# A change to a kernel

A Trainium2 kernel in raw Bass. Each change is traced through the code before it is run; then its result is given, and at the end why.

## The inputs

From the reference program:

~~~python
kernel_name = 'mk_flamingo_gated_d1_seqx_r8_0d9f3b'
~~~

The reference program's inputs, by name, type and shape:

~~~text
x: float32 [16, 64, 256]
ctx_2048: float32 [16, 64, 256]
g_xattn: float32 [1]
g_ffn: float32 [1]
L0_xattn_wq: float32 [256, 2048]
L0_xattn_wk: float32 [256, 512]
L0_xattn_wv: float32 [256, 512]
L0_xattn_wo: float32 [2048, 256]
L0_xattn_wk_ctx: float32 [256, 512]
L0_xattn_wv_ctx: float32 [256, 512]
L0_xattn_q_norm_w: float32 [128]
L0_xattn_k_norm_w: float32 [128]
L0_ffn_gate_w: float32 [256, 768]
L0_ffn_up_w: float32 [256, 768]
L0_ffn_down_w: float32 [768, 256]
L0_ffn_gate_scale: float32 [768]
L0_ffn_up_scale: float32 [768]
L0_ffn_down_scale: float32 [256]
~~~

## The kernel

This version passes the check below. Parts that the changes do not touch are left out, as marked.

~~~python
import math
from contextlib import ExitStack
import numpy as np
import concourse.bass as bass
from concourse import mybir
BATCHES, LEN, HID = 16, 64, 256
HEADS, GROUPS, DIM = 16, 4, 128
FF = 768
P = 128
TILES = BATCHES // 2
STEPS = TILES * GROUPS
HPG = HEADS // GROUPS
GW = HPG * DIM
KC = HID // P
FC = FF // P
HALF = DIM // 2
LN_EPS = 1e-5
RMS_EPS = 1e-6
MASKED = -1e30
FF_IN_SCALE = 64.0
E4M3_MIN_NORMAL = 2.0 ** -6
E4M3_ROUNDER = 1.5 * 2.0 ** 20
E4M3_OVERFLOW = 2.0 ** 120 / 460.0 * 256.0
EXPONENT_BITS = 0x7F800000
C_COS, C_SIN, C_MASK, C_ID, C_ALL = 0, DIM, 2 * DIM, 2 * DIM + LEN, 2 * DIM + LEN + P
S_KW, S_GATES, S_GATE, S_UP, S_ALL = 0, 1, 3, 3 + FC, 3 + 2 * FC
KV_KINDS = ("k_ctx", "k_self", "v_ctx", "v_self")
CHUNKS = [("kv", 0), ("kv", 1), ("q", 0), ("kv", 2), ("kv", 3), ("q", 1), ("q", 2), ("q", 3),
          ("gate", 0), ("gate", 1), ("up", 0), ("up", 1),
          ("o", 0), ("o", 1), ("o", 2), ("o", 3), ("down", 0), ("down", 1)]
FF_CHUNKS = [c for c in CHUNKS if c[0] in ("gate", "up", "down")]
WIDE = 4
NATIVE_TILES = {"kv": (3, 3, 3, 3), "q": (2, 2, 2, 2), "o": (3, 3, 2, 2)}
SPLIT_AT = {5: [("q", 0)], 6: [("q", 1), ("kv", 0)], 8: [("q", 2), ("kv", 1)], 9: [("q", 3), ("kv", 2)], 10: [("kv", 3)],
            11: [("o", 2)], 12: [("o", 3)], 13: [("o", 0)], 14: [("o", 1)]}
HIGH_PART_AT = {3: ("q", 0), 4: ("q", 1), 5: ("kv", 0), 6: ("q", 2), 7: ("kv", 1), 8: ("q", 3), 9: ("kv", 2), 10: ("kv", 3),
                11: ("o", 2), 12: ("o", 3), 13: ("o", 0), 14: ("o", 1)}
SPLIT_ORDER = [c for at in sorted(SPLIT_AT) for c in SPLIT_AT[at]]
ROUND_AT = {0: 0, 1: 1, 2: 2, 3: 3, 4: 4, 7: 5}
NAN_AT = 4
TOKENS_SPLIT_FROM = min(NATIVE_TILES["kv"][1::2] + NATIVE_TILES["q"])
TOKENS_RAW_UNTIL = max(NATIVE_TILES["kv"][1::2] + NATIVE_TILES["q"])
CTX_SPLIT_FROM = min(NATIVE_TILES["kv"][0::2])
FF_LATE = {4 * t + 6 + n: (t, piece) for t in range(TILES) for n, piece in enumerate((0, 1, 2, None))}
ROTATE_FIRST = tuple(k for k in range(12, STEPS) if k % GROUPS in (3, 0))
SHORT_OF_VECTOR = (3, STEPS + 1)
SCALE_DOWN_AT = {STEPS - 2 - FC + c: c for c in range(FC)}
LAST_STEP = STEPS + 7
WARM_MATMULS, WARM_COLS, KEEP_WARM = 11, 384, 4
MASK_COPIED_FROM, MASK_COPIED_UNTIL = 12, STEPS - GROUPS
def native(kind, i, t):
    return t < NATIVE_TILES[kind][i]
def mask_copied(s):
    return MASK_COPIED_FROM <= s < MASK_COPIED_UNTIL
def native_output(s):
    return native("o", s % GROUPS, s // GROUPS)
def outputs_split(s):
    return sum(not native_output(i) for i in range(s + 1))
def outputs_raw(s):
    return sum(native_output(i) for i in range(s + 1))
def build(nc, x, ctx_in, wq, wk, wv, wo, wk_ctx, wv_ctx,
# ... lines 62 to 64 left out
    ALU, ACT, AX = mybir.AluOpType, mybir.ActivationFunctionType, mybir.AxisListType
    with ExitStack() as stack:
        def sb(name, shape, dt=f32):
            return stack.enter_context(nc.sbuf_tensor(name, shape, dt))
        def bank(name):
            return stack.enter_context(nc.psum_tensor(name, [P, 512], f32))
        def sem(name):
            return stack.enter_context(nc.semaphore(name))
# ... lines 73 to 90 left out
        with nc.sbuf_tensor("kv_raw", [P, 4, KC, GW], f32) as kv_raw, \
                nc.sbuf_tensor("q_raw", [P, GROUPS, KC, GW], f32) as q_raw, \
                nc.sbuf_tensor("o_raw", [P, GROUPS, HPG, HID], f32) as o_raw:
# ... lines 94 to 113 left out
        q_sin = sb("q_sin", [P, HPG, DIM])
        qt = sb("qt", [P, 2, HPG, LEN])
        k_cos = sb("k_cos", [P, HPG, DIM])
        k_sin = sb("k_sin", [P, HPG, DIM])
# ... lines 118 to 149 left out
        down_y = fuse[:, :, :].rearrange("p a n -> p (a n)")
        ps_t, ps_q, ps_s, ps_o, ps_f, ps_k, ps_y, ps_p = (
            bank(n) for n in ("ps_transposed", "ps_q", "ps_scores", "ps_attn", "ps_ff", "ps_kv", "ps_y", "ps_probs"))
        UP_BANK = (ps_o, ps_p, ps_y)
# ... lines 154 to 159 left out
        mask_cleared, mask_filled, mask_set = sem("mask_cleared"), sem("mask_filled"), sem("mask_set")
# ... lines 161 to 186 left out
        down_made, down_scaled, result_ready = sem("down_made"), sem("down_scaled"), sem("result_ready")
        q_made, q_squared, q_cos_ready, q_sin_ready, q_rot_ready, ssq_moved, q_scale_ready, q_turned, qt_ready = (
            sem(n) for n in ("q_made", "q_squared", "q_cos_ready", "q_sin_ready", "q_rot_ready", "ssq_moved",
                             "q_scale_ready", "q_turned", "qt_ready"))
        scores_made, max_ready, bias_ready, exp_ready, inv_ready, probs_ready, probs_turned, pt_ready = (
            sem(n) for n in ("scores_made", "max_ready", "bias_ready", "exp_ready", "inv_ready", "probs_ready",
                             "probs_turned", "pt_ready"))
        attn_made, ot_raw_ready, ot_hi_ready, ot_lo_ready, y_made = (
            sem(n) for n in ("attn_made", "ot_raw_ready", "ot_hi_ready", "ot_lo_ready", "y_made"))
        def step(u, k):
            return u * (2 * GROUPS) + k
        def tile(u, m):
            return u * 2 + m
        def is_step(u, k):
            return not isinstance(u, int) or 0 <= step(u, k) < STEPS
        def is_tile(u, m):
            return not isinstance(u, int) or 0 <= tile(u, m) < TILES
        def run_steps(eng, one_step):
            for k in range(LAST_STEP):
                one_step(0, k)
        def at_step(u, k):
            return step(u, k) if isinstance(u, int) else None
        def kv_bank(u, m, j):
            return (ps_k, ps_f, ps_o, ps_p)[j] if first_tile(u, m) else ps_k
        def ff_bank(u, m, piece):
            if tile(u, m) == TILES - 2 and piece == 2:
                return ps_q
            return {0: ps_f, 1: ps_k, 2: ps_s, None: ps_q}[piece] if last_tile(u, m) else ps_f
        def projects_late(u, k):
            return isinstance(u, int) and (step(u, k) < 2 * GROUPS or step(u, k) >= STEPS - GROUPS)
        def tanh_part(u, m, piece):
            if last_tile(u, m) and piece:
                return probs[:, 2 * piece - 2:2 * piece, :]
            return tanh_g[:, :, :]
        def fuse_part(u, m, piece):
            if last_tile(u, m) and piece:
                return k_cos[:, 2 * piece - 2:2 * piece, :]
            return fuse[:, :, :]
        def first_tile(u, m):
            return isinstance(u, int) and tile(u, m) == 0
        def last_tile(u, m):
            return isinstance(u, int) and tile(u, m) == TILES - 1
        def four(ap):
            return ap[:, :].rearrange("p (h d) -> p h d", h=4)
        def rotated(ap):
            return ap.rearrange("p h (f j) -> p h f j", f=2)[:, :, ::-1, :]
        def halves(ap):
            return ap.rearrange("p h (f j) -> p h f j", f=2)
        def over_heads(row):
            return row.unsqueeze(1).broadcast_to([P, HPG, DIM])
        def staged(n):
            return stage[:, FF_CHUNKS.index(CHUNKS[n]), :]
        def raw_chunk(kind, i):
            return raw[kind][:, i].rearrange("p c n -> p (c n)")
        def tokens_split(t):
            return t - TOKENS_SPLIT_FROM + 1
        def context_split(t):
            return t - CTX_SPLIT_FROM + 1
        def x_tile(u, m):
            return x_sb[:, tile(u, m), :]
# ... lines 247 to 254 left out
            def load_chunk(n):
                kind, i = CHUNKS[n]
                if kind == "kv":
                    sp.dma_start(raw_chunk(kind, i), kv_parts[i]).then_inc(chunk_in[n], 16)
                elif kind == "q":
                    sp.dma_start(raw_chunk(kind, i), wq[i]).then_inc(chunk_in[n], 16)
                elif kind == "o":
                    sp.dma_start(raw_chunk(kind, i), wo[i]).then_inc(chunk_in[n], 16)
                else:
                    sp.dma_start(staged(n), ff_parts[kind][i]).then_inc(chunk_in[n], 16)
            def load_context(t):
                if t >= 2:
                    if native("kv", 0, t - 2):
                        sp.wait_ge(kv_made["k_ctx"], t - 1)
                    if native("kv", 2, t - 2):
                        sp.wait_ge(kv_made["v_ctx"], t - 1)
                    if t - 2 >= CTX_SPLIT_FROM:
                        sp.wait_ge(ctx_lo_ready, context_split(t - 2))
                sp.dma_start(ctx_t[:, t % 2, :, :].rearrange("p c n -> p (c n)"), ctx_cols[:, t, :])\
                  .then_inc(ctx_in_sem[t % 2], 16)
            def store_tile(t):
                sp.wait_ge(result_ready, t + 1)
                sp.dma_start(out_rows[:, t, :], x_sb[:, t, :]).then_inc(out_done, 16)
# ... lines 278 to 305 left out
        def _(pe):
            def high_passes(dst, lhs, rhs):
                for i in range(KC):
                    for b in range(2):
                        nc.tensor.matmul(dst, lhs(0, i), rhs(b, i), start=(i == 0 and b == 0), stop=False)
            def low_passes(dst, lhs, rhs):
                for i in range(KC):
                    last = nc.tensor.matmul(dst, lhs(1, i), rhs(0, i), start=False, stop=(i == KC - 1))
                return last
            def one_pass(dst, lhs, weights):
                for i in range(KC):
                    last = nc.tensor.matmul(dst, lhs(i), weights[:, i, :], start=(i == 0), stop=(i == KC - 1))
                return last
            def weights_ready(kind, i, t):
                if t == 0:
                    pe.wait_ge(chunk_in[CHUNKS.index((kind, i))], 16)
                if t == NATIVE_TILES[kind][i]:
                    pe.wait_ge(w_lo_ready, SPLIT_ORDER.index((kind, i)) + 1)
            def turn(dst, srcs):
                for i, src in enumerate(srcs):
                    last = nc.tensor.matmul(dst[:, i * P:(i + 1) * P], src, ident, start=True, stop=True,
                                            is_transpose=True)
                return last
# ... lines 329 to 346 left out
            def output_low(u, k):
                if is_step(u, k - 2) and not native_output(k - 2):
                    s0, g0 = k - 2, (k - 2) % GROUPS
                    pe.wait_ge(ot_lo_ready, outputs_split(s0))
                    for h in range(HPG):
                        last = nc.tensor.matmul(ps_y[:, 0:HID], ot_lo[:, h, :], w_o[0][:, g0, h, :], start=False,
                                                stop=(g0 == GROUPS - 1 and h == HPG - 1))
                    last.then_inc(y_made, 1)
            def output_projection(u, k):
                output_high(u, k)
                output_low(u, k)
            def turn_context_keys(u, k):
                m, j = divmod(k, GROUPS)
                if j == 1 and is_tile(u, m + 1):
                    pe.wait_ge(kc_ready, tile(u, m + 1) + 1)
                    turn(ps_t, [kn[:, h, :] for h in range(GROUPS)]).then_inc(kc_turned, 1)
            def warm_up():
                pe.wait_ge(ones_set, 1)
                for i in range(WARM_MATMULS):
                    nc.tensor.matmul(ps_y[:, 0:WARM_COLS], ones_bf[:, 0:P], ones_bf[:, :], start=(i == 0),
                                     stop=(i == WARM_MATMULS - 1))
            def first_projections():
                pe.wait_ge(xn_ready, 1)
                pe.wait_ge(ident_in, 16)
                turn(ps_t, [xn[:, i * P:(i + 1) * P] for i in range(KC)]).then_inc(xc_turned, 1)
                for i in range(KEEP_WARM):
                    nc.tensor.matmul(ps_y[:, 0:2 * P], ones_bf[:, 0:P], ones_bf[:, 0:2 * P], start=(i == 0),
# ... lines 374 to 378 left out
                pe.wait_ge(kc_ready, 1)
                turn(ps_t, [kn_first[:, h, :] for h in range(GROUPS)]).then_inc(kc_turned, 1)
                keys_values(0, -2)
                pe.wait_ge(ks_ready, 1)
                pe.wait_ge(kc_stored, 1)
                turn(ps_t, [kn[:, h, :] for h in range(GROUPS)]).then_inc(ks_turned, 1)
                pe.wait_ge(q_rot_ready, 1)
                turn(ps_y, [q_rot[:, h, :] for h in range(HPG)]).then_inc(q_turned, 1)
                pe.wait_ge(q_squared, 1)
                weights_ready("q", 1, 0)
                one_pass(ps_q[:, :], lambda i: xt_raw[:, 0, i, :], q_raw[:, 1]).then_inc(q_made, 1)
            def spread_nan(u, k):
                if at_step(u, k) == NAN_AT:
                    pe.wait_ge(bad_ready, 1)
                    pe.wait_ge(ones_set, 1)
                    for i in range(WIDE):
                        last = nc.tensor.matmul(ps_f[:, 0:1], ones_bf[:, 0:P], ff_bad[:, i:i + 1], start=(i == 0),
                                                stop=(i == WIDE - 1))
                    last.then_inc(nan_spread, 1)
            def feed_last(piece, bank_f):
                def pass_of(w, bank, a):
                    for i in range(2):
                        for kc in range(KC):
                            c = 2 * piece + i
                            last = nc.tensor.matmul(bank[:, i * P:(i + 1) * P], w_ff[:, w, kc, c * P:(c + 1) * P],
                                                    x2t[a][:, (TILES - 1) % 2, kc, :], start=(a == 0 and i == 0 and kc == 0),
                                                    stop=(a == 1 and kc == KC - 1), skip_group_check=True)
                    return last
# ... lines 407 to 493 left out
                    high_passes(kv_bank(u, m + 1, j)[:, :], tokens, weights)
                    if kind.endswith("self"):
                        pe.wait_ge(xt_lo_ready, tokens_split(t1))
                    else:
                        pe.wait_ge(ctx_lo_ready, context_split(t1))
                    low_passes(kv_bank(u, m + 1, j)[:, :], tokens, weights).then_inc(kv_made[kind], 1)
            def one_step(u, k):
                m, j = divmod(k, GROUPS)
                par, nxt = m % 2, (m + 1) % 2
                if is_step(u, k) and at_step(u, k) not in (0, STEPS - 1):
                    pe.wait_ge(q_rot_ready, step(u, k) + 1)
                    if j == 1 and is_tile(u, m + 1):
                        if tile(u, m + 1) >= TOKENS_SPLIT_FROM:
                            pe.wait_ge(xt_lo_ready, tokens_split(tile(u, m + 1)))
                        else:
                            pe.wait_ge(xt_raw_ready, tile(u, m + 1) + 1)
                    if j == 2 and is_tile(u, m + 1):
                        pe.wait_ge(kc_stored, tile(u, m + 1) + 1)
                    if j == 3 and is_tile(u, m - 1):
                        pe.wait_ge(x2_lo_ready, tile(u, m - 1) + 1)
                    if j == 0:
                        pe.wait_ge(ks_stored, tile(u, m) + 1)
                    turn(ps_t, [q_rot[:, h, :] for h in range(HPG)]).then_inc(q_turned, 1)
                if is_step(u, k + 1) and at_step(u, k) != 0:
                    g1 = (k + 1) % GROUPS
                    p1 = ((k + 1) // GROUPS) % 2
                    if is_step(u, k):
                        pe.wait_ge(q_sin_ready, step(u, k) + 1)
                        pe.wait_ge(q_squared, step(u, k) + 1)
                    q_tile = tile(u, (k + 1) // GROUPS)
                    is_native = native("q", g1, q_tile)
                    weights_ready("q", g1, q_tile)
                    if is_native:
                        pe.wait_ge(xt_raw_ready, q_tile + 1)
                        one_pass(ps_q[:, :], lambda i: xt_raw[:, p1, i, :], q_raw[:, g1]).then_inc(q_made, 1)
                    else:
                        tokens, weights = (lambda a, i: xt[a][:, p1, i, :]), (lambda b, i: w_q[b][:, g1, i, :])
                        pe.wait_ge(xt_hi_ready, tokens_split(q_tile))
                        high_passes(ps_q[:, :], tokens, weights)
                        pe.wait_ge(xt_lo_ready, tokens_split(q_tile))
                        low_passes(ps_q[:, :], tokens, weights).then_inc(q_made, 1)
                if not projects_late(u, k):
                    output_projection(u, k)
                if is_step(u, k):
                    pe.wait_ge(qt_ready, step(u, k) + 1)
                if j == 0 and is_tile(u, m + 1):
                    if at_step(u, k) == 0:
                        pe.wait_ge(ks_stored, 1)
                    pe.wait_ge(xn_ready, tile(u, m + 1) + 1)
                    turn(ps_t, [xn[:, i * P:(i + 1) * P] for i in range(KC)]).then_inc(xc_turned, 1)
                if j == 2 and is_tile(u, m - 1) and at_step(u, k) != STEPS - 2:
                    pe.wait_ge(x2_ready, tile(u, m - 1) + 1)
                    turn(ps_t, [x2n[:, i * P:(i + 1) * P] for i in range(KC)]).then_inc(x2_turned, 1)
                if j == 3 and is_tile(u, m + 1):
                    pe.wait_ge(ks_ready, tile(u, m + 1) + 1)
                    turn(ps_t, [kn[:, h, :] for h in range(GROUPS)]).then_inc(ks_turned, 1)
                if is_step(u, k):
                    if j == 0:
                        pe.wait_ge(ks_stored, tile(u, m) + 1)
                    if isinstance(u, int) and step(u, k) == 0:
                        pe.wait_ge(tables_ready, 6)
                    scores = four(ps_s)
                    if mask_copied(step(u, k)):
                        pe.wait_ge(mask_set, step(u, k) - MASK_COPIED_FROM + 1)
                    for r in range(0 if mask_copied(step(u, k)) else 2):
                        rows = slice(r * LEN, (r + 1) * LEN)
                        nc.tensor.matmul(scores[rows, :, rows], ident_bf[:, rows],
                                         mask[:, :].unsqueeze(1).broadcast_to([P, HPG, LEN]),
                                         start=True, stop=False, skip_group_check=True)
                    for h in range(HPG):
                        for r in range(2):
                            last = nc.tensor.matmul(scores[r * LEN:(r + 1) * LEN, h, :], qt[:, r, h, :],
                                                    kt[:, par, j, 2 * r:2 * r + 2, :],
                                                    start=False, stop=(h == HPG - 1), skip_group_check=True)
                    last.then_inc(scores_made, 1)
                if at_step(u, k) == STEPS - 2:
                    pe.wait_ge(x2_ready, TILES - 1)
                    turn(ps_t, [x2n[:, i * P:(i + 1) * P] for i in range(KC)]).then_inc(x2_turned, 1)
                if at_step(u, k) == 0:
                    keys_values(0, -1)
                if at_step(u, k) == STEPS:
                    feed_forward(u, FF_LATE.get(k))
                if is_step(u, k - 1):
                    if at_step(u, k) == 1:
                        pe.wait_ge(vs_ready, 1)
                    pe.wait_ge(probs_ready, step(u, k - 1) + 1)
                    turn(ps_p, [probs[:, i, :] for i in range(4)]).then_inc(probs_turned, 1)
                if projects_late(u, k):
                    output_high(u, k)
                    if at_step(u, k) != STEPS:
                        output_low(u, k)
                if at_step(u, k) == STEPS - 2:
                    feed_forward(u, FF_LATE[k])
                    pe.wait_ge(q_rot_ready, STEPS)
                    pe.wait_ge(x2_lo_ready, TILES - 1)
                    turn(ps_t, [q_rot[:, h, :] for h in range(HPG)]).then_inc(q_turned, 1)
                spread_nan(u, k)
                if j in (0, 3) and at_step(u, k) != STEPS:
# ... lines 592 to 615 left out
        def _(act):
            def high_part(u, k):
                if at_step(u, k) in HIGH_PART_AT:
                    kind, i = HIGH_PART_AT[step(u, k)]
                    act.wait_ge(chunk_in[CHUNKS.index((kind, i))], 16)
                    nc.scalar.activation(split[kind][0][:, i].rearrange("p c n -> p (c n)"), raw_chunk(kind, i), ACT.Copy)\
                        .then_inc(w_hi_ready, 1)
            def convert_weights(i):
                kind, c = FF_CHUNKS[i]
                act.wait_ge(quant_ready, i + 1)
                nc.scalar.activation(w_ff[:, ("gate", "up").index(kind), c, :], staged(CHUNKS.index(FF_CHUNKS[i])),
                                     ACT.Copy).then_inc(quant_done, 1)
            def square_heads(src, dst):
                for h in range(HPG):
                    last = nc.scalar.activation(squares[:, h, :], src[:, h * DIM:(h + 1) * DIM], ACT.Square,
                                                accum_out=dst[:, h:h + 1])
                return last
            def fuse_high(u, slot):
                ff_m, piece = slot or (None, None)
                if piece is not None and not last_tile(u, ff_m):
                    act.wait_ge(fuse_ready, tile(u, ff_m) * 3 + piece + 1)
                    nc.scalar.activation(fuse_hi[:, 2 * piece:2 * piece + 2, :], fuse_part(u, ff_m, piece), ACT.Copy)\
                        .then_inc(fuse_hi_ready, 1)
# ... lines 639 to 683 left out
            def one_step(u, k):
# ... lines 685 to 698 left out
                if is_step(u, k) and at_step(u, k) not in (0, STEPS - 1):
                    act.wait_ge(q_turned, step(u, k) + 1)
                    nc.scalar.activation(qt[:, :, :, :], ps_t[:, :].rearrange("p (h r l) -> p r h l", h=HPG, r=2),
                                         ACT.Copy).then_inc(qt_ready, 1)
                if is_step(u, k) and mask_copied(step(u, k)) and j == 2:
                    act.wait_ge(exp_ready, step(u, k))
                    act.wait_ge(mask_filled, 1)
                    nc.scalar.activation(four(ps_s), mask_all[:, :].unsqueeze(1).broadcast_to([P, HPG, P]), ACT.Copy)\
# ... lines 707 to 731 left out
                if j == 0 and is_tile(u, m + 1):
                    act.wait_ge(xc_turned, tile(u, m + 1) + 1)
                    if tile(u, m + 1) < TOKENS_RAW_UNTIL:
                        nc.scalar.activation(xt_raw[:, nxt, :, :].rearrange("p c n -> p (c n)"), ps_t[:, 0:HID], ACT.Copy)\
                            .then_inc(xt_raw_ready, 1)
                    if tile(u, m + 1) >= TOKENS_SPLIT_FROM:
                        nc.scalar.activation(xt[0][:, nxt, 0:KC, :].rearrange("p c n -> p (c n)"), ps_t[:, 0:HID], ACT.Copy)\
                            .then_inc(xt_hi_ready, 1)
                if j == 2 and is_tile(u, m - 1):
                    act.wait_ge(x2_turned, tile(u, m - 1) + 1)
                    nc.scalar.activation(x2t[0][:, (m - 1) % 2, :, :].rearrange("p c n -> p (c n)"), ps_t[:, 0:HID], ACT.Copy)\
                        .then_inc(x2_hi_ready, 1)
                if j == 3 and is_tile(u, m + 1):
                    act.wait_ge(ks_turned, tile(u, m + 1) + 1)
                    nc.scalar.activation(kt[:, nxt, :, 0:4:3, :],
                                         ps_t[:, :].rearrange("p (g c m) -> p g c m", g=GROUPS, c=2), ACT.Copy)\
                        .then_inc(ks_stored, 1)
                if is_step(u, k - 1):
# ... lines 750 to 759 left out
                if j == 1 and is_tile(u, m + 1):
                    act.wait_ge(kc_turned, tile(u, m + 1) + 1)
                    nc.scalar.activation(kt[:, nxt, :, 2:0:-1, :],
                                         ps_t[:, :].rearrange("p (g c m) -> p g c m", g=GROUPS, c=2), ACT.Copy,
                                         scale=k_w_col).then_inc(kc_stored, 1)
                if is_step(u, k):
                    act.wait_ge(bias_ready, step(u, k) + 1)
                    for i in range(4):
                        last = nc.scalar.activation(probs[:, i, :], ps_s[:, i * P:(i + 1) * P], ACT.Exp,
                                                    bias=exp_bias[:, i:i + 1], scale=q_scale[:, k % 2, i:i + 1],
                                                    accum_out=row_sum[:, i:i + 1])
                    last.then_inc(exp_ready, 1)
                if at_step(u, k) == STEPS - 1:
                    fuse_high(u, FF_LATE[k - 1])
# ... lines 774 to 781 left out
            def first_keys():
                act.wait_ge(xc_turned, 1)
                nc.scalar.activation(xt_raw[:, 0, :, :].rearrange("p c n -> p (c n)"), ps_t[:, 0:HID], ACT.Copy)\
                    .then_inc(xt_raw_ready, 1)
                act.wait_ge(kv_made["k_ctx"], 1)
# ... lines 787 to 793 left out
                nc.scalar.activation(kt[:, 0, :, 2:0:-1, :],
                                     ps_t[:, :].rearrange("p (g c m) -> p g c m", g=GROUPS, c=2), ACT.Copy,
                                     scale=k_w_col).then_inc(kc_stored, 1)
                nc.scalar.activation(tanh_gates[:, :], gates, ACT.Tanh).then_inc(gates_ready, 1)
# ... lines 798 to 801 left out
                nc.scalar.activation(kt[:, 0, :, 0:4:3, :],
                                     ps_t[:, :].rearrange("p (g c m) -> p g c m", g=GROUPS, c=2), ACT.Copy)\
                    .then_inc(ks_stored, 1)
                act.wait_ge(q_turned, 1)
                nc.scalar.activation(qt[:, :, :, :], ps_y[:, :].rearrange("p (h r l) -> p r h l", h=HPG, r=2),
                                     ACT.Copy).then_inc(qt_ready, 1)
                copy_values(0, -1)
            first_keys()
            run_steps(act, one_step)
        @block.vector
        def _(dve):
            def as_f32(ap):
                return ap.bitcast(f32)
# ... lines 815 to 842 left out
            def round_weights(i):
                n = CHUNKS.index(FF_CHUNKS[i])
                kind, c = FF_CHUNKS[i]
                dve.wait_ge(quant_sum, i + 1)
                nc.vector.tensor_tensor(staged(n), staged(n), quant_m[:, :], ALU.subtract)\
                    .then_inc(quant_diff if kind == "down" else quant_ready, 1)
# ... lines 849 to 863 left out
            def rope_table(n):
                dve.wait_ge(const_in, 16)
                dve.wait_ge(rows_in, 16)
                col = C_COS if n % 2 == 0 else C_SIN
                nc.vector.tensor_tensor(rope[:, n, :], const[:, col:col + DIM], rope[:, n, :], ALU.mult)\
                    .then_inc(tables_ready, 1)
            def mask_tables():
                nc.vector.tensor_copy(mask[:, :], const[:, C_MASK:C_MASK + LEN]).then_inc(tables_ready, 1)
                dve.wait_ge(ident_in, 16)
                nc.vector.tensor_copy(ident_bf[:, :], ident).then_inc(tables_ready, 1)
            def set_mask(s):
                if s == MASK_COPIED_FROM:
                    dve.wait_ge(mask_filled, 1)
                dve.wait_ge(exp_ready, s)
                nc.vector.tensor_copy(four(ps_s), mask_all[:, :].unsqueeze(1).broadcast_to([P, HPG, P])).then_inc(mask_set, 1)
            def scales():
                dve.wait_ge(small_in, 16)
                nc.vector.tensor_scalar(tanh_scale[:, :], small[:, S_GATE:S_GATE + FC], 0.5 / FF_IN_SCALE, None, ALU.mult)\
                    .then_inc(scales_ready, 1)
                nc.vector.scalar_tensor_tensor(fuse_scale[:, :], small[:, S_GATE:S_GATE + FC], 0.5 / FF_IN_SCALE ** 2,
                                               small[:, S_UP:S_UP + FC], ALU.mult, ALU.mult).then_inc(scales_ready, 1)
            def down_row_scale():
                dve.wait_ge(gates_ready, 1)
                dve.wait_ge(down_rows_in, 16)
                dve.wait_ge(nan_spread, 1)
                nc.vector.tensor_scalar(down_rows[:, :], down_rows[:, :], tanh_gates[:, 1:2], ps_f[:, 0:1],
                                        ALU.mult, ALU.add).then_inc(scales_ready, 1)
            def scale_down_weights(c):
                if c == 0:
                    dve.wait_ge(quant_done, WIDE + 2)
                    dve.wait_ge(scales_ready, 3)
                nc.vector.scalar_tensor_tensor(w_last[:, c, :], w_down[:, c, :].bitcast(f32), fuse_scale[:, c:c + 1],
                                               down_rows[:, :], ALU.mult, ALU.mult).then_inc(down_weighted, 1)
            def rotate_queries(u, k):
                m, j = divmod(k, GROUPS)
                par, nxt = m % 2, (m + 1) % 2
                if is_step(u, k + 1):
# ... lines 901 to 904 left out
                    if is_step(u, k):
                        dve.wait_ge(q_turned, step(u, k) + 1)
                    nc.vector.tensor_tensor(q_rot[:, :, :], four(ps_q), over_heads(rope[:, 0, :]), ALU.mult)\
                        .then_inc(q_cos_ready, 1)
# ... lines 909 to 918 left out
                    dve.wait_ge(tanh_ready, count)
                    gated = tanh_part(u, ff_m, piece)
                    nc.vector.scalar_tensor_tensor(gated.rearrange("p a n -> p (a n)"),
                                                   gated.rearrange("p a n -> p (a n)"), 1.0,
                                                   ff_bank(u, ff_m, piece)[:, 0:2 * P], ALU.add, ALU.mult).then_inc(gated_ready, 1)
                    dve.wait_ge(gated_ready, count)
                    if piece > 0 and not last_tile(u, ff_m):
                        dve.wait_ge(fuse_lo_ready, count - 1)
                    elif piece == 0 and is_tile(u, ff_m - 1):
                        dve.wait_ge(result_ready, tile(u, ff_m))
                    if last_tile(u, ff_m):
                        dve.wait_ge(ff_made, count)
                        nc.vector.tensor_tensor(fuse_part(u, ff_m, piece).rearrange("p a n -> p (a n)"),
                                                gated.rearrange("p a n -> p (a n)"), UP_BANK[piece][:, 0:2 * P], ALU.mult)\
                            .then_inc(fuse_ready, 1)
                        return
                    for i in range(2):
                        c = 2 * piece + i
                        last = nc.vector.scalar_tensor_tensor(fuse_part(u, ff_m, piece)[:, i, :], gated[:, i, :],
                                                              fuse_scale[:, c:c + 1],
                                                              ff_bank(u, ff_m, piece)[:, (2 + i) * P:(3 + i) * P],
                                                              ALU.mult, ALU.mult)
                    last.then_inc(fuse_ready, 1)
                if piece is None:
                    dve.wait_ge(down_made, tile(u, ff_m) + 1)
                    if not last_tile(u, ff_m):
                        dve.wait_ge(fuse_lo_ready, tile(u, ff_m) * 3 + 3)
                    if last_tile(u, ff_m):
                        nc.vector.tensor_tensor(x_tile(u, ff_m), ff_bank(u, ff_m, piece)[:, 0:HID], x_tile(u, ff_m), ALU.add)\
                            .then_inc(result_ready, 1)
                        return
                    nc.vector.tensor_tensor(down_y, ff_bank(u, ff_m, piece)[:, 0:HID], down_rows[:, :], ALU.mult)\
                        .then_inc(down_scaled, 1)
            def attention_low(u, k):
                if is_step(u, k - 2) and not native_output(step(u, k - 2)):
                    dve.wait_ge(ot_hi_ready, outputs_split(step(u, k - 2)))
                    if k - 2 == STEPS - 1:
                        dve.wait_ge(y_made, STEPS - 1)
                    nc.vector.tensor_tensor(ot_lo[:, :, :].rearrange("p h (r l) -> p r h l", r=2),
                                            ps_o[:, :].rearrange("p (r h l) -> p r h l", r=2, h=HPG),
                                            as_f32(ot_hi[:, :, :]).rearrange("p h (r l) -> p r h l", r=2), ALU.subtract)\
                        .then_inc(ot_lo_ready, 1)
            def one_step(u, k):
                m, j = divmod(k, GROUPS)
                par, nxt = m % 2, (m + 1) % 2
                if at_step(u, k) == STEPS - 1:
                    dve.wait_ge(q_turned, STEPS)
                    nc.vector.tensor_copy(qt[:, :, :, :], ps_t[:, :].rearrange("p (h r l) -> p r h l", h=HPG, r=2))\
                        .then_inc(qt_ready, 1)
                if at_step(u, k) not in SHORT_OF_VECTOR:
                    attention_low(u, k)
                if j == 2 and is_tile(u, m - 1) and at_step(u, k) != GROUPS + 2:
                    dve.wait_ge(x2_inv_ready, tile(u, m - 1) + 1)
                    if is_tile(u, m + 1):
                        dve.wait_ge(xc_turned, tile(u, m + 1) + 1)
                    nc.vector.tensor_scalar(x2n[:, :], x_tile(u, m - 1), x2_mean[:, 0:1], x2_inv[:, 0:1],
                                            ALU.subtract, ALU.mult).then_inc(x2_ready, 1)
                if is_step(u, k) and mask_copied(step(u, k)) and j != 2:
                    set_mask(step(u, k))
                if at_step(u, k) in ROTATE_FIRST:
                    rotate_queries(u, k)
                if j == 3 and is_tile(u, m + 2) and at_step(u, k) != 3:
                    dve.wait_ge(ln_inv_ready, tile(u, m + 2) + 1)
                    if is_tile(u, m + 1):
                        dve.wait_ge(xc_turned, tile(u, m + 1) + 1)
                    if is_tile(u, m - 1):
                        dve.wait_ge(x2_turned, tile(u, m - 1) + 1)
                    nc.vector.tensor_scalar(xn[:, :], x_tile(u, m + 2), ln_mean[:, 0:1], ln_inv[:, 0:1],
                                            ALU.subtract, ALU.mult).then_inc(xn_ready, 1)
                if j == 1 and is_tile(u, m + 1):
                    t1 = tile(u, m + 1)
                    dve.wait_ge(kc_squared, t1 + 1)
                    if is_tile(u, m):
                        dve.wait_ge(ks_inv_ready, t1)
                    nc.vector.tensor_scalar(k_var[:, :], k_ssq[:, :], 1.0 / DIM, RMS_EPS, ALU.mult, ALU.add)\
                        .then_inc(kc_var_ready, 1)
                if at_step(u, k) != STEPS - 1:
                    gate_and_fuse(u, FF_LATE.get(k - 1))
                if j == 2 and is_tile(u, m + 1):
                    t1 = tile(u, m + 1)
                    dve.wait_ge(kv_made["k_self"], t1 + 1)
                    dve.wait_ge(kc_turned, t1 + 1)
                    nc.vector.tensor_tensor(k_cos[:, :, :], four(kv_bank(u, m + 1, 1)), over_heads(rope[:, 2, :]), ALU.mult)
                    nc.vector.tensor_tensor(halves(k_sin[:, :, :]), rotated(four(kv_bank(u, m + 1, 1))),
                                            halves(over_heads(rope[:, 3, :])), ALU.mult).then_inc(ks_roped, 1)
                if at_step(u, k) == 1:
                    out_of_range(ROUND_AT[0])
                if j == 1 and is_tile(u, m + 1):
                    dve.wait_ge(kc_inv_ready, tile(u, m + 1) + 1)
                    if is_tile(u, m):
                        dve.wait_ge(ks_turned, tile(u, m) + 1)
                    nc.vector.tensor_tensor(kn[:, :, :], four(kv_bank(u, m + 1, 0)),
                                            k_inv[:, :].unsqueeze(2).broadcast_to([P, HPG, DIM]), ALU.mult).then_inc(kc_ready, 1)
                if at_step(u, k) not in ROTATE_FIRST and at_step(u, k) != 0:
                    rotate_queries(u, k)
                if j == 2 and is_tile(u, m - 1):
                    dve.wait_ge(x2_hi_ready, tile(u, m - 1) + 1)
                    nc.vector.tensor_tensor(x2t[1][:, (m - 1) % 2, :, :].rearrange("p c n -> p (c n)"), ps_t[:, 0:HID],
                                            x2t[0][:, (m - 1) % 2, :, :].rearrange("p c n -> p (c n)"),
                                            ALU.subtract).then_inc(x2_lo_ready, 1)
# ... lines 1019 to 1031 left out
                if j == 0 and is_tile(u, m + 1) and tile(u, m + 1) >= TOKENS_SPLIT_FROM:
                    dve.wait_ge(xt_hi_ready, tokens_split(tile(u, m + 1)))
                    nc.vector.tensor_tensor(xt[1][:, nxt, 0:KC, :].rearrange("p c n -> p (c n)"), ps_t[:, 0:HID],
                                            as_f32(xt[0][:, nxt, 0:KC, :].rearrange("p c n -> p (c n)")), ALU.subtract)\
                        .then_inc(xt_lo_ready, 1)
# ... lines 1037 to 1047 left out
                    nc.vector.tensor_scalar(xn[:, :], x_tile(u, m + 2), ln_mean[:, 0:1], ln_inv[:, 0:1],
                                            ALU.subtract, ALU.mult).then_inc(xn_ready, 1)
                if j == 2 and is_tile(u, m + 2):
                    ln_count = tile(u, m + 2) + 1
                    if isinstance(u, int) and tile(u, m + 2) == 2:
                        dve.wait_ge(x_in, 16)
                    nc.vector.bn_stats(ln_stats[:, :], x_tile(u, m + 2)).then_inc(ln_counted, 1)
                    dve.wait_ge(ln_counted, ln_count)
                if j == 1 and is_tile(u, m - 1):
                    count = tile(u, m - 1) + 1
                    dve.wait_ge(y_made, step(u, k - 2) + 1)
                    nc.vector.scalar_tensor_tensor(x_tile(u, m - 1), ps_y[:, 0:HID], tanh_gates[:, 0:1], x_tile(u, m - 1),
                                                   ALU.mult, ALU.add).then_inc(x1_ready, 1)
                    dve.wait_ge(x1_ready, count)
                    nc.vector.bn_stats(x2_stats[:, :], x_tile(u, m - 1)).then_inc(x2_counted, 1)
                    dve.wait_ge(x2_counted, count)
                if is_step(u, k + 1):
                    if is_step(u, k):
                        dve.wait_ge(q_scale_ready, step(u, k) + 1)
                    dve.wait_ge(q_squared, step(u, k + 1) + 1)
                    nc.vector.tensor_scalar(ssq_eps[:, :], ssq[:, :], DIM * RMS_EPS, None, ALU.add)\
                        .then_inc(ssq_moved, 1)
                if j == 2 and is_tile(u, m + 2):
                    nc.vector.bn_aggr(ln_mean[:, :], ln_stats[:, :]).then_inc(ln_averaged, 1)
                    dve.wait_ge(ln_averaged, ln_count)
                    if is_tile(u, m + 1):
                        dve.wait_ge(ln_inv_ready, ln_count - 1)
                    nc.vector.tensor_scalar(ln_var[:, :], ln_mean[:, 1:2], LN_EPS, None, ALU.add).then_inc(ln_var_ready, 1)
                if j == 1 and is_tile(u, m - 1):
                    nc.vector.bn_aggr(x2_mean[:, :], x2_stats[:, :]).then_inc(x2_averaged, 1)
                    dve.wait_ge(x2_averaged, count)
                    if is_tile(u, m - 2):
                        dve.wait_ge(x2_inv_ready, count - 1)
                    nc.vector.tensor_scalar(x2_var[:, :], x2_mean[:, 1:2], LN_EPS, FF_IN_SCALE ** -2, ALU.add, ALU.mult)\
                        .then_inc(x2_var_ready, 1)
                split_weights(u, k)
                if at_step(u, k) in SCALE_DOWN_AT:
                    scale_down_weights(SCALE_DOWN_AT[step(u, k)])
                if at_step(u, k) in ROUND_AT:
                    rounding_constant(ROUND_AT[step(u, k)])
                if at_step(u, k) == GROUPS + 1:
                    dve.wait_ge(x2_inv_ready, 1)
                    dve.wait_ge(xc_turned, 2)
                    nc.vector.tensor_scalar(x2n[:, :], x_tile(u, m - 1), x2_mean[:, 0:1], x2_inv[:, 0:1],
                                            ALU.subtract, ALU.mult).then_inc(x2_ready, 1)
                if is_step(u, k):
                    dve.wait_ge(exp_ready, step(u, k) + 1)
                    nc.vector.reciprocal(row_inv[:, :], row_sum[:, :]).then_inc(inv_ready, 1)
                if at_step(u, k) == NAN_AT + 1:
                    down_row_scale()
                if j == 3 and is_tile(u, m + 2) and m + 2 >= CTX_SPLIT_FROM:
                    dve.wait_ge(ctx_hi_ready, context_split(m + 2))
                    nc.vector.tensor_tensor(xt[1][:, par, KC:2 * KC, :], ctx_t[:, par, :, :],
                                            as_f32(xt[0][:, par, KC:2 * KC, :]), ALU.subtract).then_inc(ctx_lo_ready, 1)
                if at_step(u, k) in ROUND_AT:
                    round_weights(ROUND_AT[step(u, k)])
                if at_step(u, k) in ROUND_AT and at_step(u, k) != 0:
                    out_of_range(ROUND_AT[step(u, k)])
            def normalize(t):
                dve.wait_ge(x0_in if t == 0 else x1_in, 16)
                nc.vector.bn_stats(ln_stats[:, :], x_sb[:, t, :]).then_inc(ln_counted, 1)
                dve.wait_ge(ln_counted, t + 1)
                nc.vector.bn_aggr(ln_mean[:, :], ln_stats[:, :]).then_inc(ln_averaged, 1)
                dve.wait_ge(ln_averaged, t + 1)
                if t:
                    dve.wait_ge(ln_inv_ready, t)
                nc.vector.tensor_scalar(ln_var[:, :], ln_mean[:, 1:2], LN_EPS, None, ALU.add).then_inc(ln_var_ready, 1)
                dve.wait_ge(ln_inv_ready, t + 1)
                if t:
                    dve.wait_ge(xc_turned, t)
                nc.vector.tensor_scalar(xn[:, :], x_sb[:, t, :], ln_mean[:, 0:1], ln_inv[:, 0:1],
                                        ALU.subtract, ALU.mult).then_inc(xn_ready, 1)
            def first_keys_and_queries():
                by_head = k_inv[:, :].unsqueeze(2).broadcast_to([P, HPG, DIM])
                dve.wait_ge(kc_squared, 1)
                nc.vector.tensor_scalar(k_var[:, :], k_ssq[:, :], 1.0 / DIM, RMS_EPS, ALU.mult, ALU.add)\
                    .then_inc(kc_var_ready, 1)
                for n in (2, 3, 0, 1):
                    rope_table(n)
                dve.wait_ge(kc_inv_ready, 1)
                nc.vector.tensor_tensor(kn_first[:, :, :], four(kv_bank(0, 0, 0)), by_head, ALU.mult).then_inc(kc_ready, 1)
                dve.wait_ge(ks_squared, 1)
                nc.vector.tensor_scalar(k_var[:, :], k_ssq[:, :], 1.0 / DIM, RMS_EPS, ALU.mult, ALU.add)\
                    .then_inc(ks_var_ready, 1)
                dve.wait_ge(tables_ready, 4)
                nc.vector.tensor_tensor(k_cos[:, :, :], four(kv_bank(0, 0, 1)), over_heads(rope[:, 2, :]), ALU.mult)
                nc.vector.tensor_tensor(halves(k_sin[:, :, :]), rotated(four(kv_bank(0, 0, 1))),
                                        halves(over_heads(rope[:, 3, :])), ALU.mult).then_inc(ks_roped, 1)
                dve.wait_ge(q_made, 1)
                nc.vector.tensor_tensor(q_rot[:, :, :], four(ps_q), over_heads(rope[:, 0, :]), ALU.mult)\
                    .then_inc(q_cos_ready, 1)
# ... lines 1139 to 1154 left out
        def _(pool):
            def inverse_root(dst, src):
                return nc.gpsimd.tensor_tensor(dst, src, minus_half[:, 0:src.shape[1]], ALU.pow)
# ... lines 1158 to 1171 left out
            def add_rotated(u, k):
                if is_step(u, k + 1):
                    pool.wait_ge(q_sin_ready, step(u, k + 1) + 1)
                    nc.gpsimd.tensor_tensor(q_rot[:, :, :], q_rot[:, :, :], q_sin[:, :, :], ALU.add)\
                        .then_inc(q_rot_ready, 1)
            def quantize_store(i):
                kind, c = FF_CHUNKS[i]
                pool.wait_ge(quant_nan, c + 1)
                nc.gpsimd.tensor_tensor(w_down[:, c * (FC // 2):(c + 1) * (FC // 2), :].rearrange("p c n -> p (c n)"),
                                        staged(CHUNKS.index(FF_CHUNKS[i])), quant_m[:, :], ALU.add)\
                    .then_inc(quant_done, 1)
            def one_step(u, k):
                m, j = divmod(k, GROUPS)
                if j == 1 and is_tile(u, m + 1):
                    t1 = tile(u, m + 1)
                    pool.wait_ge(kc_var_ready, t1 + 1)
                    if is_tile(u, m):
                        pool.wait_ge(ks_ready, t1)
                    inverse_root(k_inv[:, :], k_var[:, :]).then_inc(kc_inv_ready, 1)
                if at_step(u, k) in ROTATE_FIRST:
                    add_rotated(u, k)
                if at_step(u, k) != STEPS - 1:
                    fuse_rest(u, FF_LATE.get(k - 1))
                if j == 2 and is_tile(u, m + 1):
                    t1 = tile(u, m + 1)
                    pool.wait_ge(ks_roped, t1 + 1)
                    nc.gpsimd.tensor_tensor(k_cos[:, :, :], k_cos[:, :, :], k_sin[:, :, :], ALU.add)\
                        .then_inc(ks_added, 1)
                if at_step(u, k) not in ROTATE_FIRST:
                    add_rotated(u, k)
                if ROUND_AT.get(k - 1, 0) >= WIDE:
                    quantize_store(ROUND_AT[k - 1])
                if j == 2 and is_tile(u, m + 1):
                    t1 = tile(u, m + 1)
                    pool.wait_ge(ks_var_ready, t1 + 1)
                    pool.wait_ge(kc_ready, t1 + 1)
                    inverse_root(k_inv[:, :], k_var[:, :]).then_inc(ks_inv_ready, 1)
                    pool.wait_ge(ks_added, t1 + 1)
                    pool.wait_ge(ks_inv_ready, t1 + 1)
                    nc.gpsimd.tensor_tensor(kn[:, :, :], k_cos[:, :, :],
                                            k_inv[:, :].unsqueeze(2).broadcast_to([P, HPG, DIM]), ALU.mult)\
                        .then_inc(ks_ready, 1)
                if is_step(u, k + 1):
                    pool.wait_ge(ssq_moved, step(u, k + 1) + 1)
                    if is_step(u, k - 1):
                        pool.wait_ge(exp_ready, step(u, k - 1) + 1)
                    inverse_root(q_scale[:, (k + 1) % 2, :], ssq_eps[:, :]).then_inc(q_scale_ready, 1)
                if j == 2 and is_tile(u, m + 2) and at_step(u, k) != 2:
                    pool.wait_ge(ln_var_ready, tile(u, m + 2) + 1)
                    if is_tile(u, m + 1):
                        pool.wait_ge(xn_ready, tile(u, m + 1) + 1)
                    inverse_root(ln_inv[:, :], ln_var[:, :]).then_inc(ln_inv_ready, 1)
                if j == 1 and is_tile(u, m - 1):
                    pool.wait_ge(x2_var_ready, tile(u, m - 1) + 1)
                    if is_tile(u, m - 2):
                        pool.wait_ge(x2_ready, tile(u, m - 2) + 1)
                    inverse_root(x2_inv[:, :], x2_var[:, :]).then_inc(x2_inv_ready, 1)
                if is_step(u, k):
                    pool.wait_ge(inv_ready, step(u, k) + 1)
                    nc.gpsimd.tensor_tensor(probs[:, :, :], probs[:, :, :],
                                            row_inv[:, :].unsqueeze(2).broadcast_to([P, 4, P]), ALU.mult).then_inc(probs_ready, 1)
                if at_step(u, k) == STEPS - 1:
                    fuse_rest(u, FF_LATE[k - 1])
                if at_step(u, k) == 2:
                    pool.wait_ge(ln_var_ready, tile(u, m + 2) + 1)
                    if is_tile(u, m + 1):
                        pool.wait_ge(xn_ready, tile(u, m + 1) + 1)
                    inverse_root(ln_inv[:, :], ln_var[:, :]).then_inc(ln_inv_ready, 1)
            def fill_mask():
                nc.gpsimd.memset(mask_all[:, :], 0.0).then_inc(mask_cleared, 1)
                pool.wait_ge(mask_cleared, 1)
                pool.wait_ge(const_in, 16)
                for r in range(2):
                    rows = slice(r * LEN, (r + 1) * LEN)
                    last = nc.gpsimd.tensor_copy(mask_all[rows, rows], const[rows, C_MASK:C_MASK + LEN])
                last.then_inc(mask_filled, 1)
                pool.wait_ge(mask_filled, 1)
# ... lines 1249 to 1269 left out
_INS = ["x", "ctx", "wq", "wk", "wv", "wo", "wk_ctx", "wv_ctx", "gate_w", "up_w", "down_w", "down_scale",
# ... lines 1271 to 1274 left out
    def by_partition(w):
        return w.reshape(KC, P, GW).transpose(1, 0, 2).reshape(P, KC * GW)
    def swapped(w):
        return np.concatenate([w[HALF:], w[:HALF]])
# ... lines 1279 to 1298 left out
def shape_constants():
    inv_freq = (1.0 / 10000.0 ** (np.arange(0, DIM, 2, dtype=np.float32) / DIM)).astype(np.float32)
    angles = np.outer(np.arange(LEN, dtype=np.float32), inv_freq)
    angles = np.concatenate([angles, angles], -1)
    sign = np.where(np.arange(DIM) < HALF, -1.0, 1.0).astype(np.float32)
    table = np.zeros((P, C_ALL), np.float32)
    table[:, C_COS:C_COS + DIM] = np.tile(np.cos(angles), (2, 1))
    table[:, C_SIN:C_SIN + DIM] = np.tile(np.sin(angles) * sign, (2, 1))
    late = np.arange(LEN)[None, :] > np.arange(LEN)[:, None]
    table[:, C_MASK:C_MASK + LEN] = np.tile(np.where(late, MASKED, 0.0), (2, 1))
    table[:, C_ID:C_ID + P] = np.eye(P)
    return table
def kernel(**inputs):
# ... lines 1312 to 1316 left out
    for name, a in ((name, np.ascontiguousarray(given[name])) for name in _INS):
        arrays[f"in_{name}_dram"] = a
        args.append(nc.dram_tensor(f"in_{name}_dram", a.shape, mybir.dt.from_np(a.dtype), kind="ExternalInput").ap())
    args.append(nc.dram_tensor("out_0_dram", (TILES * P, HID), mybir.dt.float32, kind="ExternalOutput").ap())
# ... lines 1321 to 1325 left out
~~~

## The check

Each version is built for the chip and then run in the instruction-level simulator with its race detector on. The run must end, and the outputs must be finite and agree with the reference within bounds. A version can fail by a data race, a semaphore race, a deadlock, NaN or inf, wrong values, a read of memory that it has not written, or a refusal by the build. The simulator fills memory that was never written with NaN and refuses most reads of bytes that still belong to an earlier tile.

## Change 1, to the kernel above

~~~diff
--- before.py
+++ after.py
@@ -536,6 +536,8 @@
                     output_projection(u, k)
                 if is_step(u, k):
                     pe.wait_ge(qt_ready, step(u, k) + 1)
+                if at_step(u, k) == STEPS - 1:
+                    pe.wait_ge(exp_ready, STEPS - 1)
                 if j == 0 and is_tile(u, m + 1):
                     if at_step(u, k) == 0:
                         pe.wait_ge(ks_stored, 1)
@@ -961,10 +963,6 @@
             def one_step(u, k):
                 m, j = divmod(k, GROUPS)
                 par, nxt = m % 2, (m + 1) % 2
-                if at_step(u, k) == STEPS - 1:
-                    dve.wait_ge(q_turned, STEPS)
-                    nc.vector.tensor_copy(qt[:, :, :, :], ps_t[:, :].rearrange("p (h r l) -> p r h l", h=HPG, r=2))\
-                        .then_inc(qt_ready, 1)
                 if at_step(u, k) not in SHORT_OF_VECTOR:
                     attention_low(u, k)
                 if j == 2 and is_tile(u, m - 1) and at_step(u, k) != GROUPS + 2:
@@ -1090,6 +1088,10 @@
                     dve.wait_ge(xc_turned, 2)
                     nc.vector.tensor_scalar(x2n[:, :], x_tile(u, m - 1), x2_mean[:, 0:1], x2_inv[:, 0:1],
                                             ALU.subtract, ALU.mult).then_inc(x2_ready, 1)
+                if at_step(u, k) == STEPS - 2:
+                    dve.wait_ge(q_turned, STEPS)
+                    nc.vector.tensor_copy(qt[:, :, :, :], ps_t[:, :].rearrange("p (h r l) -> p r h l", h=HPG, r=2))\
+                        .then_inc(qt_ready, 1)
                 if is_step(u, k):
                     dve.wait_ge(exp_ready, step(u, k) + 1)
                     nc.vector.reciprocal(row_inv[:, :], row_sum[:, :]).then_inc(inv_ready, 1)
~~~

### Trace

1. Hunks in order.
 - PE `one_step`: adds `pe.wait_ge(exp_ready, STEPS - 1)` after the `qt_ready` wait, at step 31 only. It touches semaphore `exp_ready` and guards bank `ps_s`.
 - DVE `one_step`, top: the step 31 block is removed (wait `q_turned` 32, copy `ps_t` to `qt`, increment `qt_ready`).
 - DVE `one_step`, late: the same block is inserted at `STEPS - 2`, before `reciprocal`. No shape or count changes.

2. Numbers: TILES = 8, GROUPS = 4, STEPS = 32. Step 30 has m = 7, j = 2; step 31 has m = 7, j = 3. Trips 0, 1 and 16 contain neither condition, so their streams are unchanged. ACT skips its `qt` copy at 31, so `qt_ready` still reaches 32 with exactly one DVE increment.

3. Does the earlier DVE wait close a cycle? `q_turned` 32 is issued late in PE step 30, after `pe.wait_ge(q_rot_ready, STEPS)` and `pe.wait_ge(x2_lo_ready, TILES - 1)`. DVE makes `x2_lo_ready` 7 at step 30 in the `j == 2 and is_tile(u, m - 1)` block, above the copy. `q_rot_ready` 32 comes from Pool `add_rotated(30)`. Step 30 is not in `ROTATE_FIRST`, so that call stands below `fuse_rest` and above the probs multiply needing `inv_ready` 31. Its DVE input, `rotate_queries(u, 30)`, also precedes the copy. These two waits need nothing behind the copy.

4. Other PE waits before that turn at step 30: `qt_ready` 31 comes from ACT; `x2_ready` 7 from DVE near the step's start; `probs_ready` 30 needs `inv_ready` 30, the reciprocal of step 29. `output_low` handles s0 = 28 and needs `ot_lo_ready`, from `attention_low(u, 30)` early in the DVE step. `feed_forward(u, FF_LATE[30])` takes (6, 0). Its body is left out. The preceding user of `ps_f` is (5, None), whose DVE reader is `gate_and_fuse(u, FF_LATE.get(29))`, also above the copy. No printed dependency needs reciprocal 30, so the cycle is not shown.

5. Does the copy hold back something needed for `exp_ready` 31? ACT exp 30 waits for `bias_ready` 31. The row-maximum lines are omitted, but the DVE text from `split_weights` to the new block is printed and contains none, so that work does not stand between those points. After the copy comes `reciprocal`, which itself waits for exp 30. Pool's next `q_scale` uses `ssq_moved` 32, also above the copy.

6. `qt` overwrite: scores 30 read `qt[:, r, h, :]` on PE, and DVE now writes it without first passing `exp_ready` 31. Can scores 30 still be reading? The transpose that increments `q_turned` to 32 stands after those matmuls on PE. The Trainium skill states that matmuls start and complete in program order and that an engine-attached increment fires on completion. Waiting for 32 therefore covers the reads. ACT's earlier write is ordered by `qt_ready` 31, PE, then `q_turned` 32.

7. `ps_t`: ACT's x2 copy precedes `x2_hi_ready` 7, which precedes the DVE subtraction and `x2_lo_ready` 7, then PE's q transpose, then the DVE copy. At step 31 the printed PE turns into `ps_t` are off: the `j == 3` turn needs tile 8 and the query turn excludes 31. The next x2 turn, at step 34, is behind PE's `qt_ready` 32 wait. No bank conflict appears. The fp32 DVE copy from PSUM to SBUF is the same legal operand pair as before.

8. `ps_s`: formerly `qt_ready` 32 implied reciprocal 30, hence `exp_ready` 31, hence exp 30 had finished reading `ps_s`. Moving the copy above the reciprocal loses that. Is the replacement exact? Each step's last exp adds one, so after step 30 the count is 31, equal to `STEPS - 1`. The PE wait precedes the step 31 mask matmul with `start=True`; `mask_copied(31)` is false because the bound is 28. The row-maximum read is upstream of `bias_ready` and exp 30, so it is covered too.

9. Did PE lose another ordering through reciprocal 30? After the new wait, PE does mask and scores into `ps_s`, then waits `probs_ready` 31, which itself follows `inv_ready` 31 through Pool. `projects_late` moves the output projection behind it. Nothing else uses the lost edge.

10. The riskiest new access is the step 31 write of `ps_s`, closed by `pe.wait_ge(exp_ready, STEPS - 1)`. The residual doubt is hidden waits in `feed_forward`; the printed order gives them no reason to need reciprocal 30. The forecast is a pass.

Verdict before the run: it passes the check (chance of passing: 93 in 100).

### Result

The version passed the check.

## Why change 1 passed

A near version failed with a data race:

~~~text
PsumBankConflict: PSUM bank conflict (core 0): PE WRITE(ps_scores) and the earlier Activation READ(ps_scores) both use PSUM bank 2, partitions 0-31, and nothing orders them: the earlier instruction is Activation instruction #550 and engine PE is only synchronized with Activation instructions through #546.
Prior Instruction I-3432 : ACT Activation out=[dt.float32@probs_set+384:[[512, 128], [1, 128]], dt.float32@row_sum_set+3:[[4, 128], [1, 1]]] in=[dt.float32@ps_scores_set+384:[[512, 128], [1, 128]], dt.float32@exp_bias_set+3:[[4, 128], [1, 1]], dt.float32@q_scale_set+3:[[8, 128], [1, 1]], 0] func=ActivationFunctionType.Exp  update:S[exp_ready]++1
[cut]
~~~

From that version to this one:

~~~diff
--- before.py
+++ after.py
@@ -537,4 +537,6 @@
                 if is_step(u, k):
                     pe.wait_ge(qt_ready, step(u, k) + 1)
+                if at_step(u, k) == STEPS - 1:
+                    pe.wait_ge(exp_ready, STEPS - 1)
                 if j == 0 and is_tile(u, m + 1):
                     if at_step(u, k) == 0:
~~~

The weak place is bank `ps_s` at the last step. Before the change, DVE copied `ps_t` to `qt` at `STEPS - 1`, after the previous step's `dve.wait_ge(exp_ready, step(u, k) + 1)`, whose value at step 30 is 31. PE's wait for `qt_ready` 32 therefore also implied that the four `ACT.Exp` reads of `ps_s` at step 30 had ended.

The change puts the copy above that DVE wait, so `qt_ready` 32 no longer implies it. The added `pe.wait_ge(exp_ready, STEPS - 1)` restores the order: the last Exp of each step increments once, so 31 means step 30 is done. It stands before the step 31 mask matmul that writes `scores` with `start=True`.

The near version lacks only these two lines. Its message names PE WRITE(ps_scores) against Activation instruction #550, an Exp reading `ps_scores_set+384` and incrementing `exp_ready`, with PE synchronized only through #546. Offset 384 is `i` = 3, the last of four Exps, so #546 lies before all four if their ids are consecutive. That this is step 30's Exp is likely; the message prints no step number. The rule, that two engines on one bank and quadrant must be ordered, comes from the message and the Trainium skill's PSUM page.

On a chip. No chip run of this version is shown, and a pass in the simulator leaves that open.

The trace in hindsight. The forecast was right. Step 8 decided it: it found the lost implication and matched 31 to `STEPS - 1`. Step 6 closed `qt` through PE's program order and `q_turned` 32.

Step 9 holds: at step 31 `projects_late` is true, since 31 is at least `STEPS - GROUPS` = 28, so the printed code runs `output_high` after the wait on `probs_ready` for `step(u, k - 1) + 1`, which is 31, and that value follows `inv_ready` 31, the reciprocal of step 30.

Steps 4 and 5 rested on left-out lines, `feed_forward` and the row maximum. The pass settles for the simulator that no cycle arises.

To carry over. When a copy that signals another engine is moved above a wait, list what its semaphore used to imply through that wait, and check that each PSUM reuse relying on it has its own wait with the right count.
